# A change to a kernel

A Trainium2 kernel in raw Bass. Each change is traced through the code before it is run; then its result is given, and at the end why.

## The inputs

From the reference program:

~~~python
kernel_name = 'mk_prb_d1_jaxref_r8_f050e0'
~~~

The reference program's inputs, by name, type and shape:

~~~text
L0_attn_x: float32 [2, 1024, 128]
L0_attn_Wq: float32 [128, 128]
L0_attn_Wk: float32 [128, 128]
L0_attn_Wv: float32 [128, 128]
L0_attn_g_scale: float32 []
L0_ffn_g1: float32 [128]
L0_ffn_g2: float32 [128]
L0_ffn_wq: float32 [128, 128]
L0_ffn_wk: float32 [128, 32]
L0_ffn_wv: float32 [128, 32]
L0_ffn_wo: float32 [128, 128]
L0_ffn_gate: float32 [128, 4]
L0_ffn_w1: float32 [4, 128, 384]
L0_ffn_w2: float32 [4, 384, 128]
L0_ffn_w3: float32 [4, 128, 384]
~~~

## The kernel

This version passes the check below. Parts that the changes do not touch are left out, as marked.

~~~python
from contextlib import ExitStack
import concourse.bass as bass
from concourse import mybir
F32 = mybir.dt.float32
F32R = mybir.dt.float32r
ALU = mybir.AluOpType
ACT = mybir.ActivationFunctionType
AX = mybir.AxisListType
P = 128
BATCH, SEQ, DIM = 2, 1024, 128
TILES = BATCH * SEQ // P
SEQ_TILES = SEQ // P
CT = 4
CHUNKS = TILES // CT
CHUNK = CT * P
HEADS, KV_HEADS, HD = 16, 4, 8
GROUP = 4
GROUPS = HEADS // GROUP
ITERS = BATCH * GROUPS
EXPERTS, HIDDEN = 4, 384
HT = HIDDEN // P
QK_HEADS = 2 * HEADS
ROPE_HEADS = HEADS + KV_HEADS
GROUP_ROPE = GROUP + 1
QK_COLS, ROPE_COLS, V_COLS = 2 * DIM, ROPE_HEADS * HD, DIM + KV_HEADS * HD
# ... lines 26 to 29 left out
BANK = 512
HALVES = 2
HALF_COLS = HALVES * HD
PRODUCT_ROWS = 4 * HD
MAX_ROWS = PRODUCT_ROWS + 1
SHIFT_ROW = PRODUCT_ROWS + 1
SCORE_ROWS = 64
HEAD_ROWS = 64
COS_GROUP_COLS = GROUP * HALF_COLS
ROPE_GROUP_COLS = GROUP_ROPE * HALF_COLS
PAIRS = ((0, 1), (2, 3))
ALL = (0, 1, 2, 3)
COS, CAUSAL = 0, 1
ALL_STEPS = [(COS, half, j, pair, half * BANK, BANK) for half in range(2) for j in range(SEQ_TILES) for pair in PAIRS]
COS_STEPS = len(ALL_STEPS)
for _half in range(2):
    for _j in range((_half + 1) * CT):
        _q0 = max(_j * P, _half * BANK)
        _width = (_half + 1) * BANK - _q0
        ALL_STEPS += [(CAUSAL, _half, _j, heads, _q0, _width) for heads in ((ALL,) if _width <= 256 else PAIRS)]
STEPS = len(ALL_STEPS)
UNITS, UNIT_OF_STEP, LAST_STEP = [], [], []
for _n, _step in enumerate(ALL_STEPS):
    if UNITS and UNITS[-1] == _step[:3]:
        LAST_STEP[-1] = _n
    else:
        UNITS.append(_step[:3])
        LAST_STEP.append(_n)
    UNIT_OF_STEP.append(len(UNITS) - 1)
UNITS_AN_ITERATION = len(UNITS)
# ... lines 60 to 66 stand in the diff
    return kind == CAUSAL and half == j // CT
def unit_steps(iters):
    at = []
    for n in range(iters * UNITS_AN_ITERATION):
        it, u = divmod(n, UNITS_AN_ITERATION)
        last = it * STEPS + LAST_STEP[u]
        step = last + (3 if on_diagonal(u) else 2)
# ... lines 74 to 82 stand in the diff
             ((4, 512, 128, True), (6, 512, 384, True)), ((7, 512, 512, True),)]
MAX_JOBS = [(pair, fill) for fill in range(len(MAX_FILLS)) for pair in range(2)]
EARLY = 10
FIRST_JOBS = [("rope", 0, 0), ("rope", 0, 1)]
EARLY_STEPS = (30, 32, 34, 35, 41, 42, 46, 48, 49, 51)
MAX_STEPS = (8, 10, 12, 14, 16, 18, 19, 22)
FIRST_MAX_STEPS = (4, 5, 7, 8, 10, 11, 13, 14, 16, 17, 19, 20, 21, 22, 23, 25, 26, 27)
def jobs_of(it):
    more = it < ITERS - 1
    out = [(37, 0, ("out", it, 1)), (46, 0, ("out", it, 2))]
    if it == 0:
        out += [(step, 0, ("max", 0, n)) for n, step in enumerate(FIRST_MAX_STEPS)]
        out += [(24, 0, ("out", 0, 0)), (29, 0, ("neg_max", 0, 0)), (12, 0, ("rope", 1, 0)), (15, 0, ("rope", 1, 1))]
        out += [(step, 0, ("cos", 1, n)) for n, step in enumerate((28, 30))]
    else:
        out += [(step, 0, ("max", it, EARLY + n)) for n, step in enumerate(MAX_STEPS)]
# ... lines 99 to 105 left out
JOBS = [(-1, 0, job) for job in FIRST_JOBS]
# ... lines 107 to 110 left out
for _n, (_step, _place, _job) in enumerate(JOBS):
# ... lines 112 to 118 left out
    return max(_exps.get(bank, 0) for bank in banks), max(_fills.get(bank, 0) for bank in banks)
def _add_job(n):
    step, place, (kind, it, a) = JOBS[n]
# ... lines 122 to 131 left out
for _n in range(-1, END + 1):
    if 0 <= _n < ITERS * STEPS:
        _step = _n % STEPS
# ... lines 135 to 147 left out
def build(nc, x, wq_cos, wk_cos, wv_cos, g_scale, g1, g2, wq, wk, wv, wo, gate, w1, w2, w3,
          cos_table, sin_table, out):
    ctx = ExitStack()
    with ctx:
        def sb(name, shape, dt=F32):
            return ctx.enter_context(nc.sbuf_tensor(name, shape, dt))
        def sem(name):
            return ctx.enter_context(nc.semaphore(name))
        def rounded(ap):
            return ap.bitcast(F32R)
# ... lines 158 to 166 left out
        ident = sb("ident", [P, P])
        mask_q = sb("mask_q", [P, BANK])
        stat = sb("stat", [P, TILES, 6])
        s_mean, s_diff, s_var = sb("s_mean", [P, TILES]), sb("s_diff", [P, TILES]), sb("s_var", [P, TILES])
        roots = sb("roots", [P, 2, TILES])
        scales = sb("scales", [P, 2, TILES])
        parts_cos = sb("parts_cos", [P, TILES * QK_HEADS * HALF_COLS])
        parts_rope = sb("parts_rope", [P, TILES * ROPE_HEADS * HALF_COLS])
# ... lines 175 to 185 stand in the diff
        neg_piece = sb("neg_piece", [P, GROUP, SEQ_TILES, 2])
        neg_max = sb("neg_max", [P, GROUP, SEQ_TILES])
        neg_max_parts = sb("neg_max_parts", [P, P])
        out_t = sb("out_t", [P, SEQ])
# ... lines 190 to 192 left out
        probs = sb("probs", [P, PROB_SLOTS, GROUP, BANK])
        masked_scores = sb("masked_scores", [P, 2, BANK], mybir.dt.bfloat16)
# ... lines 195 to 206 left out
        rope_a_of_chunk = [part(start, CT * ROPE_COLS) for start in (5120, 6784)]
# ... lines 208 to 212 left out
        f_stage = [part(7168 + 512 * i, CHUNK) for i in range(2)]
        sum_sq = s_mean
        logits = sb("logits", [P, TILES, EXPERTS])
        g_exp, g_rank = sb("g_exp", [P, TILES, EXPERTS]), sb("g_rank", [P, TILES, EXPERTS])
# ... lines 217 to 223 stand in the diff
        def aux(fill):
            return ps[:, FILL_BANK[fill], :]
        def slot(n):
            return ps[:, SLOTS[SLOT[n]][0]:SLOTS[SLOT[n]][0] + 2, :]
# ... lines 228 to 233 left out
        constants_made = sem("constants_made")
        buffers_cleared = sem("buffers_cleared")
        rows_cleared = sem("rows_cleared")
        weights_scaled = sem("weights_scaled")
        cos_shift_steps = sem("cos_shift_steps")
# ... lines 239 to 245 left out
        q_and_k_copied = sem("q_and_k_copied")
# ... lines 247 to 253 left out
        rope_input_ready = sem("rope_input_ready")
        rope_steps = sem("rope_steps")
        first_halves = sem("first_halves")
        cos_halves = sem("cos_halves")
        rope_halves = sem("rope_halves")
        first_parts_in_psum = sem("first_parts_in_psum")
        first_parts_copied = sem("first_parts_copied")
        first_rows_in_psum = sem("first_rows_in_psum")
        first_rows_copied = sem("first_rows_copied")
        other_rows_copied = sem("other_rows_copied")
        choices_made = sem("choices_made")
        scores_ready = sem("scores_ready")
        probs_ready = sem("probs_ready")
# ... lines 267 to 286 left out
        def step_scores(n):
            kind, half, j, heads, q0, width = ALL_STEPS[n % STEPS]
            if len(heads) == 2:
                return slot(n)[:, :, 0:width]
            return slot(n)[:, :, 0:2 * width].rearrange("p i (a n) -> p i a n", a=2)
        def unit_probs(unit):
            return probs[:, unit % PROB_SLOTS, :, :]
        def step_probs(n):
            it, step = divmod(n, STEPS)
            kind, half, j, heads, q0, width = ALL_STEPS[step]
            lo = q0 - half * BANK
            to = unit_probs(it * UNITS_AN_ITERATION + UNIT_OF_STEP[step])
            if len(heads) == 2:
                return to[:, heads[0]:heads[0] + 2, lo:lo + width]
            return to[:, :, lo:lo + width].rearrange("p (a i) n -> p i a n", i=2)
        def halves_of(c):
# ... lines 303 to 315 stand in the diff
        @block.sync
        def _(sp):
            for c in range(CHUNKS):
# ... lines 319 to 321 left out
                sp.dma_start(dst, src).then_inc(x_landed[c], 16)
            sp.dma_start(g1_col[:, :], g1).then_inc(small_landed, 16)
            sp.dma_start(g2_col[:, :], g2).then_inc(small_landed, 16)
            sp.dma_start(g_col[:, :], g_scale).then_inc(small_landed, 16)
            sp.dma_start(cos_t[:, :], cos_table).then_inc(tables_landed, 16)
            sp.dma_start(sin_t[:, :], sin_table).then_inc(tables_landed, 16)
            sp.dma_start(w_o[:, :], wo).then_inc(rest_landed, 16)
            sp.dma_start(w_gate[:, 0:EXPERTS], gate).then_inc(rest_landed, 16)
            def copy_rows(signal, to, row, of, first, rows):
                sp.dma_start(to[row:row + rows, :], of[first:first + rows, :]).then_inc(signal, 16)
            def lay_out_queries(signal, to, of):
                for h in range(GROUP):
                    base, first = (h % 2) * HEAD_ROWS, h * HALF_COLS
                    copy_rows(signal, to[:, h // 2, :], base, of, first, HALF_COLS)
                    copy_rows(signal, to[:, h // 2, :], base + HALF_COLS, of, first, HALF_COLS)
            def lay_out_key(signal, to, base, of, first):
                copy_rows(signal, to, base, of, first, HALF_COLS)
                copy_rows(signal, to, base + HALF_COLS, of, first + HD, HD)
                copy_rows(signal, to, base + HALF_COLS + HD, of, first, HD)
            def lay_out_cos(it):
                sp.wait_ge(aux_read, fills_through("cos", it, 1))
                if it >= 2:
# ... lines 344 to 353 stand in the diff
            def lay_out_rope(it):
                sp.wait_ge(aux_read, fills_through("rope", it, 1))
                if it >= 2:
                    sp.wait_ge(scores_ready, (it - 1) * STEPS)
                if it < 2:
                    sp.wait_ge(rows_cleared, 2 * it + 2)
                for i in range(2):
                    lay_out_key(rope_laid[it % 2], k_causal_t[it % 2], i * HEAD_ROWS, parts_t["rope"], COS_GROUP_COLS)
                lay_out_queries(rope_laid[it % 2], q_causal_t[it % 2], parts_t["rope"])
            lay_out_rope(0)
            for it in range(ITERS):
                if it < ITERS - 1:
                    lay_out_rope(it + 1)
                if it == GROUPS:
                    sp.dma_start(w_1, w1.rearrange("e i h -> i e h")).then_inc(expert_weights_landed, 16)
                    sp.dma_start(w_3, w3.rearrange("e i h -> i e h")).then_inc(expert_weights_landed, 16)
                    sp.dma_start(w_2, w2.rearrange("e (h i) d -> i (e h) d", i=P)).then_inc(expert_weights_landed, 16)
                sp.wait_ge(aux_read, fills_through("neg_max", it, 0))
# ... lines 372 to 377 left out
            for c in range(CHUNKS):
                b, t0 = divmod(c * CT, SEQ_TILES)
                dst = out[b, t0 * P:(t0 + CT) * P, :].rearrange("(t p) d -> p t d", p=P)
                sp.wait_ge(experts_done["outputs_summed"], (c + 1) * EXPERTS + 2)
                sp.dma_start(dst, x_tok[:, c * CHUNK:(c + 1) * CHUNK].rearrange("p (t d) -> p t d", t=CT))\
                  .then_inc(experts_done["stored"], 16)
            sp.wait_ge(experts_done["stored"], 16 * CHUNKS)
        @block.gpsimd
        def _(pool):
            pool.memset(ident[:, :], 0.0).then_inc(constants_made, 1)
            pool.memset(mask_q[:, :], 0.0).then_inc(constants_made, 1)
            pool.wait_ge(constants_made, 2)
            pool.affine_select(out=ident[:, :], in_=ident[:, :], compare_op=ALU.not_equal, fill=1.0,
                               base=0, pattern=[[-1, P]], channel_multiplier=1).then_inc(constants_made, 1)
            diagonal = mask_q[:, BANK - P:BANK]
            pool.affine_select(out=diagonal, in_=diagonal, compare_op=ALU.is_ge, fill=MASKED,
                               base=0, pattern=[[-1, P]], channel_multiplier=1).then_inc(constants_made, 1)
# ... lines 395 to 403 left out
            pool.memset(v_causal_pad[1][:, :, HD:HD + 1], 1.0).then_inc(buffers_cleared, 1)
            pool.wait_ge(buffers_cleared, 9)
            def clear_rows(i):
# ... lines 407 to 425 stand in the diff
                pool.wait_ge(rope_input_ready, c + 1)
                if c:
                    pool.wait_ge(rope_steps, 4 * c)
                if c >= 2:
                    pool.wait_ge(rope_halves, c - 1)
                rope_in, rope_a = rope_in_of_chunk[c % 2], rope_a_of_chunk[c % 2]
                table = slice((c % 2) * CT * HD, (c % 2 + 1) * CT * HD)
                cos_c = cos_t[:, table].rearrange("p (t d) -> p t d", t=CT)
                sin_c = sin_t[:, table].rearrange("p (t d) -> p t d", t=CT)
                r_in = rope_in.rearrange("p (t h d) -> p t h d", t=CT, d=HD)
                r_a = rope_a.rearrange("p (t h d) -> p t h d", t=CT, d=HD)
                r_b = rope_b.rearrange("p (t h d) -> p t h d", t=CT, d=HD)
                half = HD // 2
                pool.tensor_tensor(r_a, r_in, cos_c.unsqueeze(2).to_broadcast([P, CT, ROPE_HEADS, HD]),
                                   ALU.mult).then_inc(rope_steps, 1)
                for to, of in ((0, half), (half, 0)):
                    pool.tensor_tensor(r_b[:, :, :, to:to + half], r_in[:, :, :, of:of + half],
                                       sin_c[:, :, to:to + half].unsqueeze(2)
# ... lines 444 to 454 stand in the diff
                    pool.wait_ge(value_units_done, (it - 1) * UNITS_AN_ITERATION)
                width = KV_HEADS * HD
                for t in range(SEQ_TILES):
                    at = (b * SEQ_TILES + t) * width + g * HD
                    ins = pool.tensor_copy(v_causal_pad[it % 2][:, t, 0:HD], v_causal[:, at:at + HD])
                ins.then_inc(v_causal_padded, 1)
            def pad_cos_values(it):
                b, g = it // GROUPS, it % GROUPS
                if it:
                    pool.wait_ge(value_units_done, (it - 1) * UNITS_AN_ITERATION + COS_UNITS)
                for t in range(SEQ_TILES):
                    at = (b * SEQ_TILES + t) * DIM + g * GROUP * HD
# ... lines 467 to 483 stand in the diff
                    kind, half, j = UNITS[u]
                    if j == 2 and it < ITERS - 1:
                        pad_causal_values(it + 1)
                        pad_cos_values(it + 1)
                    pool.wait_ge(probs_ready, it * STEPS + LAST_STEP[u] + 1)
                    triangle = unit_probs(it * UNITS_AN_ITERATION + u)[:, :, (j % CT) * P:(j % CT + 1) * P]
# ... lines 490 to 494 left out
                pool.tensor_tensor(x_heads, x_heads, att_cos[:, :, :], ALU.add).then_inc(ffn_in_done["cos_added"], 1)
# ... lines 496 to 502 left out
        def _(act):
# ... lines 504 to 511 left out
            act.wait_ge(constants_made, 4)
# ... lines 513 to 515 left out
            def copy_xt(c):
# ... lines 517 to 519 left out
                act.activation(xn_t[c % 2], ps[:, 6 + c % 2, :], ACT.Copy).then_inc(xt_ready, 1)
            def copy_projections(c):
# ... lines 522 to 524 left out
                unit = units_of_chunk[c % 2]
                act.activation(unit.rearrange("p (t n) -> p t n", t=CT), ps[:, 0:CT, 0:QK_COLS], ACT.Copy)\
                   .then_inc(q_and_k_copied, 1)
# ... lines 528 to 530 left out
                act.activation(v_cos[:, c * CHUNK:(c + 1) * CHUNK].rearrange("p (b t n) -> p b t n", b=2, t=2),
                               v_ps[:, :, :, 0:DIM], ACT.Copy).then_inc(v_copied, 1)
                act.wait_ge(q_and_k_copied, c + 1)
                act.wait_ge(norm_squares_ready, c)
                act.activation(squares, unit, ACT.Square).then_inc(squares_ready, 1)
# ... lines 536 to 538 left out
            def write_first_halves(c):
                cos_parts, rope_parts = halves_of(c)
                act.wait_ge(units_normalised, c + 1)
                act.activation(rounded(cos_parts[:, 0]), units_of_chunk[c % 2], ACT.Copy).then_inc(first_halves, 1)
                act.wait_ge(rope_steps, 4 * c + 4)
                rope_a = rope_a_of_chunk[c % 2]
                act.activation(rounded(rope_parts[:, 0]), rope_a.rearrange("p (h d) -> p h d", d=HD), ACT.Copy)\
                   .then_inc(first_halves, 1)
# ... lines 547 to 551 left out
                copy_projections(c)
                write_first_halves(c - 1)
                root_norms(c)
            for half in range(2):
# ... lines 556 to 564 stand in the diff
                it = n // STEPS
# ... lines 566 to 573 stand in the diff
                elif n == 2 * len(PAIRS):
                    act.wait_ge(cos_halves, CHUNKS)
                    act.wait_ge(rope_halves, CHUNKS - 1)
# ... lines 577 to 587 stand in the diff
                if c >= 2:
                    act.wait_ge(ffn_in_done["projected"], c - 1)
                act.activation(att_t[c % 2], ps[:, c % 2, :], ACT.Copy).then_inc(ffn_in_done["copied"], 1)
            def square(c):
# ... lines 592 to 596 left out
            act.wait_ge(value_units_done, ITERS * UNITS_AN_ITERATION)
# ... lines 598 to 609 left out
            act.wait_ge(gating_done["products"], CHUNKS)
            act.activation(att_t[0], ps[:, 7, :], ACT.Copy).then_inc(gating_done["logits_copied"], 1)
            act.wait_ge(gating_done["weight_steps"], 2)
            act.activation(g_exp[:, :, :], logits[:, :, :], ACT.Exp).then_inc(gating_done["logit_exps"], 1)
            for c in range(CHUNKS):
                for k in range(EXPERTS * HT):
                    act.wait_ge(experts_done["up_products"], c * (EXPERTS * HT) + (k + 1))
                    act.wait_ge(experts_done["hidden"], c * (EXPERTS * HT) + (k + 1))
                    act.activation(gated[k % 2], ps[:, k % 2, :], ACT.Silu).then_inc(experts_done["silus"], 1)
        @block.vector
        def _(dve):
# ... lines 621 to 632 left out
            dve.tensor_tensor(s_mean[:, :], stat[:, :, 1], stat[:, :, 4], ALU.add).then_inc(dve_steps_stats, 1)
            dve.tensor_tensor(s_diff[:, :], stat[:, :, 1], stat[:, :, 4], ALU.subtract).then_inc(dve_steps_stats, 1)
# ... lines 635 to 639 left out
            dve.tensor_scalar(s_mean[:, :], s_mean[:, :], 0.5, None, ALU.mult).then_inc(dve_steps_stats, 1)
# ... lines 641 to 648 left out
            def write_xn(c):
                for t in range(c * CT, (c + 1) * CT):
                    dve.tensor_scalar(xn[:, t * DIM:(t + 1) * DIM], x_tok[:, t * DIM:(t + 1) * DIM],
                                      s_mean[:, t:t + 1], scales[:, 0, t:t + 1],
                                      ALU.subtract, ALU.mult).then_inc(xn_made, 1)
            def read_projections(c):
                r1 = scales[:, 1, c * CT:(c + 1) * CT]
                dve.wait_ge(q_and_k_copied, c + 1)
# ... lines 657 to 659 left out
                dve.tensor_tensor(rope_in.rearrange("p (t n) -> p t n", t=CT), ps[:, 0:CT, QK_COLS:QK_COLS + ROPE_COLS],
                                  r1.unsqueeze(2).to_broadcast([P, CT, ROPE_COLS]), ALU.mult)\
                   .then_inc(rope_input_ready, 1)
# ... lines 663 to 665 left out
                dve.tensor_tensor(v_causal[:, c * width:(c + 1) * width].rearrange("p (b t n) -> p b t n", b=2, t=2),
                                  v_ps[:, :, :, DIM:V_COLS],
                                  r1.rearrange("p (b t) -> p b t", b=2).unsqueeze(3)
                                  .to_broadcast([P, 2, 2, KV_HEADS * HD]), ALU.mult).then_inc(v_read, 1)
                dve.wait_ge(squares_ready, c + 1)
                dve.tensor_reduce(norms, squares.rearrange("p (h d) -> p h d", d=HD), AX.X, ALU.add)\
                   .then_inc(norm_squares_ready, 1)
            def normalise_units(c):
# ... lines 674 to 676 left out
                inv_q, inv_k = [inv_norms.rearrange("p (g w h) -> p w g h", w=2, h=GROUP)[:, w] for w in range(2)]
                dve.tensor_scalar(inv_q, inv_q, 1.0 / NORM_EPS, g_col[:, :], ALU.min, ALU.mult).then_inc(dve_steps_proj, 1)
                dve.tensor_scalar(inv_k, inv_k, 1.0 / NORM_EPS, None, ALU.min).then_inc(dve_steps_proj, 1)
                dve.wait_ge(dve_steps_proj, 3 * c + 3)
# ... lines 681 to 686 stand in the diff
                dve.tensor_tensor(rounded(cos_parts[:, 1]), units_of_chunk[c % 2], cos_parts[:, 0], ALU.subtract)\
                   .then_inc(cos_halves, 1)
            def empty_max(m, it, head, fill):
                at = 0
# ... lines 691 to 693 left out
                for t, key, keys, diagonal in MAX_FILLS[fill]:
                    to, scores = neg_piece[:, head, t, key // BANK:key // BANK + 1], aux(m)[:, at:at + keys]
                    if diagonal:
                        ins = dve.tensor_tensor_reduce(
                            out=masked_scores[:, head % 2, at:at + keys], in0=scores, in1=mask_q[:, BANK - keys:BANK],
                            scale=-1.0, scalar=BIG, op0=ALU.add, op1=ALU.min, accum_out=to)
                    else:
                        ins = dve.tensor_reduce(to, scores, AX.X, ALU.max, negate=True)
                    at += keys
                ins.then_inc(aux_read, 1)
            def normalise(m, it, which):
                b, g = it // GROUPS, it % GROUPS
                half = which % 2
# ... lines 707 to 718 left out
                dve.tensor_tensor(dst.rearrange("p t (h d) -> p t h d", h=GROUP), o[:, :, :, 0:HD],
                                  recip[:, which % 2, :, :].unsqueeze(3).to_broadcast([P, CT, GROUP, HD]),
                                  ALU.mult).then_inc(aux_read, 1)
            recips = [0]
            def empty_banks(n):
                kind, it, a = JOBS[n][2]
                m = FIRST_FILL[n]
                if kind in ("cos", "rope"):
                    rows = 2 * COS_GROUP_COLS if kind == "cos" else ROPE_GROUP_COLS
# ... lines 728 to 734 stand in the diff
                    dve.tensor_copy(rounded(parts_t[kind][0:rows, a * BANK:(a + 1) * BANK]), aux(m)[0:rows, :])\
                       .then_inc(aux_read, 1)
                elif kind == "neg_max":
                    if it >= 1:
# ... lines 739 to 741 left out
                elif kind == "max":
# ... lines 743 to 749 left out
            def shift_of_maxima(read, it):
# ... lines 751 to 757 left out
                dve.tensor_copy(rounded(halves[:, 0]), neg_max[:, :, :]).then_inc(neg_max_steps, 1)
# ... lines 759 to 761 left out
            def copy_sums(n):
                it, u = divmod(n, UNITS_AN_ITERATION)
                kind, half, j = UNITS[u]
                which = 2 * kind + half
                dve.wait_ge(value_units_done, n + 1)
                if kind == CAUSAL:
                    dve.wait_ge(aux_filled, fills_through("out", it, half))
                elif it:
                    dve.wait_ge(aux_filled, fills_through("out", it - 1, 2 + half))
                dve.tensor_copy(out_t[:, half * BANK:(half + 1) * BANK], acc).then_inc(sums_copied, 1)
# ... lines 772 to 775 left out
            dve.tensor_scalar(q_cols, q_cols, g1_col[:, :], float(HD) ** -0.5, ALU.mult, ALU.mult)\
               .then_inc(weights_scaled, 1)
            dve.tensor_scalar(k_cols, k_cols, g1_col[:, :], None, ALU.mult).then_inc(weights_scaled, 1)
            dve.tensor_scalar(w_v[:, DIM:V_COLS], w_v[:, DIM:V_COLS], g1_col[:, :], None, ALU.mult)\
               .then_inc(weights_scaled, 1)
            for c in range(1, CHUNKS):
                write_xn(c)
            dve.tensor_scalar(neg_abs_g[:, :], g_col[:, :], -1.0, None, ALU.mult).then_inc(cos_shift_steps, 1)
            dve.wait_ge(cos_shift_steps, 1)
            dve.tensor_tensor(neg_abs_g[:, :], neg_abs_g[:, :], g_col[:, :], ALU.min).then_inc(cos_shift_steps, 1)
# ... lines 786 to 810 stand in the diff
                chunk = slice(c * CHUNK, (c + 1) * CHUNK)
                dve.wait_ge(ffn_in_done["projected"], c + 1)
                dve.tensor_tensor(xn[:, chunk], xn[:, chunk], ps[:, 2 + c % 2, :], ALU.add)\
                   .then_inc(ffn_in_done["residual"], 1)
            def sum_squares(c):
                dve.wait_ge(ffn_in_done["squares"], c + 1)
                dve.tensor_reduce(sum_sq[:, c * CT:(c + 1) * CT], f_stage[c % 2].rearrange("p (t d) -> p t d", t=CT),
                                  AX.X, ALU.add).then_inc(ffn_in_done["squares_summed"], 1)
# ... lines 819 to 881 left out
            def add_expert(c, e):
# ... lines 883 to 885 left out
                for t in range(CT):
                    acc_t = x_tok[:, c * CHUNK + t * DIM:c * CHUNK + (t + 1) * DIM]
                    at = (c * CT + t) * EXPERTS + e
# ... lines 889 to 892 left out
            for c in range(CHUNKS):
                for e in range(EXPERTS):
                    for h in range(HT):
# ... lines 896 to 899 left out
                        dve.tensor_tensor(hidden[e % 2][:, h, :], gated[k % 2], ps[:, 2 + k % 2, :], ALU.mult)\
# ... lines 901 to 903 left out
                    if e:
                        add_expert(c, e - 1)
                add_expert(c, EXPERTS - 1)
# ... lines 907 to 912 stand in the diff
                    pe.wait_ge(xt_ready, c - 1)
                for t in range(CT):
                    at = (c * CT + t) * DIM
                    ins = pe.transpose(ps[:, 6 + c % 2, t * P:(t + 1) * P], xn[:, at:at + DIM], ident[:, :])
# ... lines 917 to 922 stand in the diff
                              start=True, stop=True)
                pe.wait_ge(v_read, c)
                for t in range(CT):
# ... lines 926 to 934 stand in the diff
                m = FIRST_FILL[n]
                exps, fills = FILL_READ[m]
                if kind == "max":
                    exps, fills = max(exps, FILL_READ[m + 1][0]), max(fills, FILL_READ[m + 1][1])
                if exps:
                    pe.wait_ge(probs_ready, exps)
                if fills:
                    pe.wait_ge(aux_read, fills)
                if kind == "max":
# ... lines 944 to 946 left out
                    at = 0
                    for t, key, keys, diagonal in MAX_FILLS[fill]:
                        at += keys
                        for i in range(2):
                            rows = slice(i * HEAD_ROWS, i * HEAD_ROWS + MAX_ROWS)
# ... lines 952 to 965 left out
                elif kind == "rope":
                    for t in range(CT):
                        at = (b * SEQ_TILES + a * CT + t) * ROPE_HEADS * HALF_COLS + g * ROPE_GROUP_COLS
                        ins = pe.transpose(aux(m)[0:ROPE_GROUP_COLS, t * P:(t + 1) * P],
                                           parts_rope[:, at:at + ROPE_GROUP_COLS], ident[:, :])
                elif kind == "neg_max":
                    ins = pe.transpose(aux(m)[:, 0:P], neg_max_parts[:, :], ident[:, :])
                else:
                    for t in range(CT):
                        lo = (a % 2 * CT + t) * P
                        ins = pe.transpose(aux(m)[:, t * P:(t + 1) * P], out_t[:, lo:lo + P], ident[:, :])
                ins.then_inc(aux_filled, 1)
            def score_step(n):
                it = n // STEPS
                kind, half, j, heads, q0, width = ALL_STEPS[n % STEPS]
                if n % STEPS == 0:
# ... lines 982 to 990 stand in the diff
                if exps:
                    pe.wait_ge(probs_ready, exps)
                if fills:
                    pe.wait_ge(aux_read, fills)
                for h in heads:
# ... lines 996 to 1002 stand in the diff
                    at = a * width if len(heads) == GROUP else 0
                    ins = pe.matmul(slot(n)[:, i, at:at + width], rounded(keys[:, j * P:(j + 1) * P]),
                                    rounded(queries[:, q0:q0 + width]), start=True, stop=True, skip_group_check=True)
                ins.then_inc(scores_ready, 1)
            def value_unit(n):
                it, u = divmod(n, UNITS_AN_ITERATION)
                kind, half, j = UNITS[u]
                pe.wait_ge(probs_ready, it * STEPS + LAST_STEP[u] + 1)
                if j == 0:
                    if n:
                        pe.wait_ge(sums_copied, it * 4 + 2 * kind + half)
                    if half == 0:
                        pe.wait_ge(v_causal_padded if kind == CAUSAL else v_cos_padded, it + 1)
                if on_diagonal(u):
                    pe.wait_ge(masked_zeroed, it * MASKS + j + 1)
                lo = (j % CT) * P if on_diagonal(u) else 0
                for h in range(GROUP):
                    v = v_causal_pad[it % 2][:, j, :] if kind == CAUSAL else v_cos_pad[:, j, h, :]
                    ins = pe.matmul(acc[32 * h:32 * h + 32, lo:], v, unit_probs(n)[:, h, lo:],
                                    start=j == 0, stop=True, skip_group_check=True)
                ins.then_inc(value_units_done, 1)
            warm_up(EARLY_WARM_UP, 5)
# ... lines 1025 to 1031 left out
            pe.wait_ge(rope_halves, 2)
            for n in range(len(FIRST_JOBS)):
                fill_banks(n)
            pe.wait_ge(cos_halves, 2)
            for half in range(2):
                pe.wait_ge(aux_read, half + 1)
# ... lines 1038 to 1053 stand in the diff
                if n < ITERS * STEPS:
# ... lines 1055 to 1062 stand in the diff
                if c >= 2:
                    pe.wait_ge(ffn_in_done["copied"], c - 1)
                for t in range(CT):
                    ins = pe.transpose(ps[:, c % 2, t * P:(t + 1) * P], att_causal[:, c * CT + t, :], ident[:, :])
                ins.then_inc(ffn_in_done["transposed"], 1)
            def project_out(c):
# ... lines 1069 to 1071 left out
                for t in range(CT):
                    ins = pe.matmul(ps[:, 2 + c % 2, t * DIM:(t + 1) * DIM], att_t[c % 2][:, t * P:(t + 1) * P],
# ... lines 1074 to 1077 left out
            pe.wait_ge(probs_ready, ITERS * STEPS)
# ... lines 1079 to 1094 left out
            def gate(c):
                pe.wait_ge(gating_done["copied"], c + 1)
                pe.matmul(ps[32 * c:32 * c + 32, 7, :], w_gate[:, :], xf_t[:, c * CHUNK:(c + 1) * CHUNK],
                          start=True, stop=True, skip_group_check=True).then_inc(gating_done["products"], 1)
# ... lines 1099 to 1161 left out
~~~

## The check

Each version is built for the chip and then run in the instruction-level simulator with its race detector on. The run must end, and the outputs must be finite and agree with the reference within bounds. A version can fail by a data race, a semaphore race, a deadlock, NaN or inf, wrong values, a read of memory that it has not written, or a refusal by the build. The simulator fills memory that was never written with NaN and refuses most reads of bytes that still belong to an earlier tile. The race detector takes semaphore waits and drains, with what follows from them, as order. Queue order serves between TensorE's matmuls and transposes, except in the row-tile case below; on another engine it does not order a compute instruction's write after an earlier compute instruction's read, whatever the distance. It also counts as data races, when nothing orders them, two engines on one PSUM bank and 32-partition quadrant, reads included; two matmuls from different row tiles of one tiling mode into one bank and quadrant; and two Pool instructions in which different Q7 cores both read or both write the same 16 partitions, the cores being counted from each operand's start partition. A wait on an engine's compute instruction covers its earlier compute instructions. Most reads of SBUF or PSUM bytes last written under another tensor's name are refused, padding included.

## Change 1, to the kernel above

~~~diff
--- before.py
+++ after.py
@@ -60,7 +60,7 @@
 COS_UNITS = sum(u[0] == COS for u in UNITS)
 MASKS = SEQ_TILES
 PROB_SLOTS = 4
-EARLY_WARM_UP, WARM_UP = 28, 4
+EARLY_WARM_UP, BETWEEN_CHUNKS, WARM_UP = 28, 6, 6
 LAST_OF_HALF = [n for n, u in enumerate(UNITS) if n + 1 == len(UNITS) or UNITS[n + 1][:2] != u[:2]]
 def on_diagonal(unit):
     kind, half, j = UNITS[unit]
@@ -74,9 +74,14 @@
         if n:
             step = max(step, at[-1] + (3 if UNITS[u][2] == 0 else 1))
         at.append(step)
+    for n, (kind, half, j) in enumerate(UNITS * iters):
+        if kind == CAUSAL and j == half * CT + 2:
+            at[n] = at[n + 1]
     return at
 UNIT_STEP = unit_steps(ITERS)
-UNITS_AT = {step: n for n, step in enumerate(UNIT_STEP)}
+UNITS_AT = {}
+for _n, _step in enumerate(UNIT_STEP):
+    UNITS_AT.setdefault(_step, []).append(_n)
 END = UNIT_STEP[-1] + 1
 MAX_FILLS = [((4, 0, 512, False),), ((5, 0, 512, False),), ((6, 0, 512, False),), ((7, 0, 512, False),),
              ((0, 0, 128, True), (2, 0, 384, True)), ((1, 0, 256, True), (5, 512, 256, True)), ((3, 0, 512, True),),
@@ -175,11 +180,12 @@
         v_cos = sb("v_cos", [P, TILES * DIM])
         v_causal = sb("v_causal", [P, TILES * KV_HEADS * HD])
         q_cos_t = [sb(f"q_cos_t{i}", [P, 2, SEQ]) for i in range(2)]
-        k_cos_t = [sb(f"k_cos_t{i}", [P, SEQ]) for i in range(2)]
+        k_cos_t = [sb(f"k_cos_t{i}", [P, 2, SEQ]) for i in range(2)]
         q_causal_t = [sb(f"q_causal_t{i}", [P, 2, SEQ]) for i in range(2)]
         k_causal_t = [sb(f"k_causal_t{i}", [P, SEQ]) for i in range(2)]
         parts_t = {n: sb(f"parts_t_{n}", [P, SEQ]) for n in ("cos", "rope")}
-        choose_q, choose_k = sb("choose_q", [P, 2, P]), sb("choose_k", [P, P])
+        choose = sb("choose", [P, 4, P])
+        rest_of_q, rest_of_k = sb("rest_of_q", [P, 1]), sb("rest_of_k", [P, 1])
         neg_max_t = sb("neg_max_t", [2 * GROUP * SEQ_TILES, P])
         v_cos_pad = sb("v_cos_pad", [P, SEQ_TILES, GROUP, 32])
         v_causal_pad = [sb(f"v_causal_pad{i}", [P, SEQ_TILES, 32]) for i in range(2)]
@@ -217,7 +223,7 @@
         g_cmp = sb("g_cmp", [P, 6, TILES])
         comb = sb("comb", [P, TILES * EXPERTS])
         neg_abs_g = sb("neg_abs_g", [P, 1])
-        cos_shift = sb("cos_shift", [P, 1])
+        cos_shift, shift_parts, shift_rows = sb("cos_shift", [P, 1]), sb("shift_parts", [P, 2]), sb("shift_rows", [P, 2])
         unused = sb("unused", [P, 3])
         ps = ctx.enter_context(nc.psum_tensor("ps", [P, 8, BANK], F32))
         acc = ps[:, 4, :]
@@ -303,13 +309,11 @@
             width_cos, width_rope = CT * QK_HEADS * HALF_COLS, CT * ROPE_HEADS * HALF_COLS
             return [flat[:, c * width:(c + 1) * width].rearrange("p (h s d) -> p s h d", s=HALVES, d=HD)
                     for flat, width in ((parts_cos, width_cos), (parts_rope, width_rope))]
-        def cos_row(h):
-            return (h % 2 * 2 + h // 2) * PRODUCT_ROWS
         def cos_parts_of(it, a, t):
             at = ((it // GROUPS * SEQ_TILES + a * CT + t) * GROUPS + it % GROUPS) * 2 * COS_GROUP_COLS
             return parts_cos[:, at:at + 2 * COS_GROUP_COLS]
         def first_rows(i, half):
-            to = (q_cos_t[0][:, 0, :], q_cos_t[0][:, 1, :], k_cos_t[0])[i]
+            to = (q_cos_t, k_cos_t)[i // 2][0][:, i % 2, :]
             return rounded(to[:, half * BANK:(half + 1) * BANK])
         def rope_columns(c):
             return w_qk[:, QK_COLS:].rearrange("p (g c) -> p g c", g=GROUPS)[:, :, c]
@@ -344,10 +348,11 @@
                     sp.wait_ge(scores_ready, (it - 2) * STEPS + COS_STEPS)
                 signal = cos_laid[it % 2]
                 if it == 1:
-                    sp.wait_ge(rows_cleared, 5)
+                    sp.wait_ge(rows_cleared, 6)
                 for h in range(GROUP):
-                    first = cos_row(h)
-                    lay_out_key(signal, k_cos_t[it % 2], first, parts_t["cos"], COS_GROUP_COLS + h * HALF_COLS)
+                    first = h % 2 * HEAD_ROWS
+                    lay_out_key(signal, k_cos_t[it % 2][:, h // 2, :], first, parts_t["cos"],
+                                COS_GROUP_COLS + h * HALF_COLS)
                     for i in range(2):
                         copy_rows(signal, q_cos_t[it % 2][:, h // 2, :], first + i * HALF_COLS, parts_t["cos"],
                                   h * HALF_COLS, HALF_COLS)
@@ -407,19 +412,22 @@
                 pool.memset(q_causal_t[i][:, :, :], 0.0).then_inc(rows_cleared, 1)
                 pool.memset(k_causal_t[i][:, :], 1.0).then_inc(rows_cleared, 1)
             clear_rows(0)
-            pool.memset(choose_q[:, :, :], 0.0).then_inc(choices_made, 1)
+            pool.memset(choose[:, :, :], 0.0).then_inc(choices_made, 1)
+            pool.memset(rest_of_k[:, :], 0.0).then_inc(choices_made, 1)
             pool.wait_ge(constants_made, 4)
-            pool.wait_ge(choices_made, 1)
+            pool.wait_ge(choices_made, 2)
+            for i in range(2):
+                pool.memset(rest_of_k[i * HEAD_ROWS + PRODUCT_ROWS:(i + 1) * HEAD_ROWS, :], 1.0).then_inc(choices_made, 1)
             for a in range(2):
                 ones_q = ident[:, 2 * a * HALF_COLS:2 * (a + 1) * HALF_COLS].rearrange("p (i s) -> p i s", i=2)
-                to_q = choose_q[:, a, :].rearrange("p (i a r) -> p i a r", i=2, a=2)[:, :, a, :]
+                to_q = choose[:, a, :].rearrange("p (i r) -> p i r", i=2)
                 for first in (0, HALF_COLS):
                     pool.tensor_copy(rounded(to_q[:, :, first:first + HALF_COLS]), ones_q).then_inc(choices_made, 1)
                 ones_k = ident[:, COS_GROUP_COLS + 2 * a * HALF_COLS:COS_GROUP_COLS + 2 * (a + 1) * HALF_COLS]
                 ones_k = ones_k.rearrange("p (i s) -> p i s", i=2)
-                to_k = choose_k[:, :].rearrange("p (i a r) -> p i a r", i=2, a=2)[:, :, a, :]
+                to_k = choose[:, 2 + a, :].rearrange("p (i r) -> p i r", i=2)
                 for to, of in ((to_k[:, :, 0:HALF_COLS], ones_k), (to_k[:, :, HALF_COLS:HALF_COLS + HD], ones_k[:, :, HD:]),
-                               (to_k[:, :, HALF_COLS + HD:], ones_k[:, :, 0:HD])):
+                               (to_k[:, :, HALF_COLS + HD:PRODUCT_ROWS], ones_k[:, :, 0:HD])):
                     pool.tensor_copy(rounded(to), of).then_inc(choices_made, 1)
             pool.wait_ge(tables_landed, 32)
             def rotate(c):
@@ -444,11 +452,6 @@
                                        .to_broadcast([P, CT, ROPE_HEADS, half]), ALU.mult).then_inc(rope_steps, 1)
                 pool.wait_ge(rope_steps, 4 * c + 3)
                 pool.tensor_tensor(rope_a, rope_a, rope_b, ALU.add).then_inc(rope_steps, 1)
-            def write_second_rope_halves(c):
-                rope_parts, rope_a = halves_of(c)[1], rope_a_of_chunk[c % 2]
-                pool.wait_ge(first_halves, 2 * c + 2)
-                pool.tensor_tensor(rounded(rope_parts[:, 1]), rope_a.rearrange("p (h d) -> p h d", d=HD), rope_parts[:, 0],
-                                   ALU.subtract).then_inc(rope_halves, 1)
             def pad_causal_values(it):
                 b, g = it // GROUPS, it % GROUPS
                 if it >= 2:
@@ -467,17 +470,17 @@
                     one = v_cos[:, at:at + GROUP * HD].rearrange("p (h d) -> p h d", h=GROUP)
                     ins = pool.tensor_copy(v_cos_pad[:, t, :, 0:HD], one)
                 ins.then_inc(v_cos_padded, 1)
-            rotate(0)
-            for c in range(1, CHUNKS):
+            for c in range(CHUNKS):
                 rotate(c)
-                write_second_rope_halves(c - 1)
             pool.wait_ge(v_copied, 2)
             pool.wait_ge(v_read, 2)
             pad_cos_values(0)
-            write_second_rope_halves(CHUNKS - 1)
             pad_causal_values(0)
             clear_rows(1)
-            pool.memset(q_cos_t[1][:, :, :], 0.0).then_inc(rows_cleared, 1)
+            pool.wait_ge(cos_shift_steps, 9)
+            pool.tensor_copy(rounded(q_cos_t[1][:, :, :]), rest_of_q[:, :].unsqueeze(2).to_broadcast([P, 2, SEQ]))\
+                .then_inc(rows_cleared, 1)
+            pool.memset(k_cos_t[1][:, :, :], 1.0).then_inc(rows_cleared, 1)
             for it in range(ITERS):
                 b, g = it // GROUPS, it % GROUPS
                 for u in (u for u in range(UNITS_AN_ITERATION) if on_diagonal(u)):
@@ -556,9 +559,12 @@
                 act.wait_ge(first_parts_in_psum, half + 1)
                 act.activation(rounded(parts_t["cos"][:, half * BANK:(half + 1) * BANK]), ps[:, 6 + half, :], ACT.Copy)\
                    .then_inc(first_parts_copied, 1)
-            for i in range(3):
+            act.wait_ge(cos_shift_steps, 9)
+            act.wait_ge(choices_made, 14)
+            for i in range(4):
                 act.wait_ge(first_rows_in_psum, i + 1)
-                act.activation(first_rows(i, 0), ps[:, 5 + i, :], ACT.Copy).then_inc(first_rows_copied, 1)
+                act.activation(first_rows(i, 0), ps[:, 4 + i, :], ACT.Identity, bias=(rest_of_q, rest_of_k)[i // 2][:, :])\
+                   .then_inc(first_rows_copied, 1)
             load_table(0, ACT.Exp)
             write_first_halves(CHUNKS - 1)
             for n in range(ITERS * STEPS):
@@ -566,8 +572,6 @@
                 number = it * UNITS_AN_ITERATION + UNIT_OF_STEP[n % STEPS]
                 if number >= PROB_SLOTS and (n % STEPS == 0 or UNIT_OF_STEP[n % STEPS - 1] != UNIT_OF_STEP[n % STEPS]):
                     act.wait_ge(value_units_done, number - PROB_SLOTS + 1)
-                if n == 0:
-                    act.wait_ge(cos_shift_steps, 3)
                 if n == len(PAIRS):
                     act.wait_ge(cos_halves, CHUNKS - 1)
                     act.wait_ge(rope_steps, 4 * (CHUNKS - 1))
@@ -577,11 +581,7 @@
                 elif n == 3 * len(PAIRS):
                     act.wait_ge(rope_halves, CHUNKS)
                 act.wait_ge(scores_ready, n + 1)
-                if ALL_STEPS[n % STEPS][0] == COS:
-                    act.activation(step_probs(n), step_scores(n), ACT.Exp, bias=cos_shift[:, :])\
-                       .then_inc(probs_ready, 1)
-                else:
-                    act.activation(step_probs(n), step_scores(n), ACT.Exp).then_inc(probs_ready, 1)
+                act.activation(step_probs(n), step_scores(n), ACT.Exp).then_inc(probs_ready, 1)
             load_table(1, ACT.Sqrt)
             def copy_attention(c):
                 act.wait_ge(ffn_in_done["transposed"], c + 1)
@@ -681,6 +681,11 @@
                 unit_h = units_of_chunk[c % 2].rearrange("p (h d) -> p h d", d=HD)
                 dve.tensor_tensor(unit_h, unit_h, inv_norms.unsqueeze(2).to_broadcast([P, CT * QK_HEADS, HD]),
                                   ALU.mult).then_inc(units_normalised, 1)
+            def write_second_rope_halves(c):
+                rope_parts, rope_a = halves_of(c)[1], rope_a_of_chunk[c % 2]
+                dve.wait_ge(first_halves, 2 * c + 2)
+                dve.tensor_tensor(rounded(rope_parts[:, 1]), rope_a.rearrange("p (h d) -> p h d", d=HD), rope_parts[:, 0],
+                                   ALU.subtract).then_inc(rope_halves, 1)
             def write_second_cos_halves(c):
                 cos_parts = halves_of(c)[0]
                 dve.wait_ge(first_halves, 2 * c + 1)
@@ -728,7 +733,7 @@
                     if kind == "rope" and it >= 1:
                         dve.wait_ge(rope_laid[(it - 1) % 2], ((it - 1) // 2 + 1) * LAID["rope"])
                     if kind == "cos" and it == 1:
-                        dve.wait_ge(first_rows_in_psum, 6)
+                        dve.wait_ge(first_rows_in_psum, 8)
                     elif kind == "cos":
                         dve.wait_ge(cos_laid[(it - 1) % 2], it // 2 * LAID["cos"])
                     dve.wait_ge(aux_filled, m + 1)
@@ -786,25 +791,44 @@
             dve.wait_ge(cos_shift_steps, 2)
             dve.tensor_scalar(cos_shift[:, :], neg_abs_g[:, :], COS_BOUND, 0.0, ALU.add, ALU.min)\
                .then_inc(cos_shift_steps, 1)
+            dve.wait_ge(constants_made, 4)
+            for s in range(HALVES):
+                dve.tensor_tensor(shift_rows[:, s:s + 1], ident[:, SHIFT_ROW + s:SHIFT_ROW + s + 1],
+                                  ident[:, HEAD_ROWS + SHIFT_ROW + s:HEAD_ROWS + SHIFT_ROW + s + 1], ALU.add)\
+                   .then_inc(cos_shift_steps, 1)
+            dve.wait_ge(cos_shift_steps, 5)
+            dve.tensor_copy(rounded(shift_parts[:, 0:1]), cos_shift[:, :]).then_inc(cos_shift_steps, 1)
+            dve.wait_ge(cos_shift_steps, 6)
+            dve.tensor_tensor(rounded(shift_parts[:, 1:2]), cos_shift[:, :], shift_parts[:, 0:1], ALU.subtract)\
+               .then_inc(cos_shift_steps, 1)
+            dve.wait_ge(cos_shift_steps, 7)
+            dve.tensor_tensor(shift_rows[:, :], shift_rows[:, :], shift_parts[:, :], ALU.mult).then_inc(cos_shift_steps, 1)
+            dve.wait_ge(cos_shift_steps, 8)
+            dve.tensor_tensor(rest_of_q[:, :], shift_rows[:, 0:1], shift_rows[:, 1:2], ALU.add).then_inc(cos_shift_steps, 1)
             read_projections(0)
             normalise_units(0)
             for c in range(1, CHUNKS):
                 read_projections(c)
                 write_second_cos_halves(c - 1)
+                write_second_rope_halves(c - 1)
                 normalise_units(c)
                 if c == 2:
                     for n in range(len(FIRST_JOBS)):
                         empty_banks(n)
             write_second_cos_halves(CHUNKS - 1)
-            for i in range(3):
-                dve.wait_ge(first_rows_in_psum, 4 + i)
-                dve.tensor_copy(first_rows(i, 1), ps[:, 5 + i, :]).then_inc(other_rows_copied, 1)
+            write_second_rope_halves(CHUNKS - 1)
+            dve.wait_ge(choices_made, 14)
+            for i in range(4):
+                dve.wait_ge(first_rows_in_psum, 5 + i)
+                dve.tensor_scalar(first_rows(i, 1), ps[:, 4 + i, :], (rest_of_q, rest_of_k)[i // 2][:, :], None, ALU.add)\
+                   .then_inc(other_rows_copied, 1)
             dve.wait_ge(buffers_cleared, 9)
             for n in range(END + 1):
                 for job in JOBS_AT.get((n, 0), []):
                     empty_banks(job)
-                if n in UNITS_AT and UNITS_AT[n] % UNITS_AN_ITERATION in LAST_OF_HALF:
-                    copy_sums(UNITS_AT[n])
+                for unit in UNITS_AT.get(n, []):
+                    if unit % UNITS_AN_ITERATION in LAST_OF_HALF:
+                        copy_sums(unit)
                 for job in JOBS_AT.get((n, 1), []):
                     empty_banks(job)
             def add_attention(c):
@@ -907,6 +931,9 @@
         @block.tensor
         def _(pe):
             pe.wait_ge(constants_made, 4)
+            def warm_up(products, wait_bank):
+                for _ in range(products):
+                    pe.matmul(ps[:, wait_bank, 0:P], ident[:, :], ident[:, :], start=True, stop=True)
             def transpose_xn(c):
                 pe.wait_ge(xn_made, CT * c + CT)
                 if c >= 2:
@@ -917,6 +944,8 @@
                 ins.then_inc(xt_in_psum, 1)
             def project_chunk(c):
                 pe.wait_ge(xt_ready, c + 1)
+                if c:
+                    warm_up(BETWEEN_CHUNKS, 6 + c % 2)
                 pe.wait_ge(rope_input_ready, c)
                 for t in range(CT):
                     pe.matmul(ps[:, t, 0:QK_COLS + ROPE_COLS], xn_t[c % 2][:, t * P:(t + 1) * P], w_qk[:, :],
@@ -926,9 +955,6 @@
                     v_out = ps[:, 4 + t // 2, (t % 2) * V_COLS:(t % 2 + 1) * V_COLS]
                     ins = pe.matmul(v_out, xn_t[c % 2][:, t * P:(t + 1) * P], w_v[:, :], start=True, stop=True)
                 ins.then_inc(projected, 1)
-            def warm_up(products, wait_bank):
-                for _ in range(products):
-                    pe.matmul(ps[:, wait_bank, 0:P], ident[:, :], ident[:, :], start=True, stop=True)
             def fill_banks(n):
                 kind, it, a = JOBS[n][2]
                 b, g = it // GROUPS, it % GROUPS
@@ -982,9 +1008,9 @@
                     if it:
                         pe.wait_ge(cos_laid[it % 2], (it + 1) // 2 * LAID["cos"])
                     else:
-                        pe.wait_ge(first_rows_copied, 3)
-                if n == FIRST_MAX_STEPS[0]:
-                    pe.wait_ge(other_rows_copied, 3)
+                        pe.wait_ge(first_rows_copied, 4)
+                if n == 3:
+                    pe.wait_ge(other_rows_copied, 4)
                 if n % STEPS == COS_STEPS:
                     pe.wait_ge(neg_max_laid, (it + 1) * LAID["neg_max"])
                 exps, fills = STEP_READ[n]
@@ -996,7 +1022,7 @@
                     i, a = h % 2, h // 2
                     if kind == COS:
                         rows = slice(i * HEAD_ROWS, (i + 1) * HEAD_ROWS)
-                        keys, queries = k_cos_t[it % 2][rows, :], q_cos_t[it % 2][rows, a, :]
+                        keys, queries = k_cos_t[it % 2][rows, a, :], q_cos_t[it % 2][rows, a, :]
                     else:
                         rows = slice(i * HEAD_ROWS, i * HEAD_ROWS + SCORE_ROWS)
                         keys, queries = k_causal_t[it % 2][rows, :], q_causal_t[it % 2][rows, a, :]
@@ -1038,16 +1064,19 @@
                 for t in range(CT):
                     ins = pe.transpose(ps[:, 6 + half, t * P:(t + 1) * P], cos_parts_of(0, half, t), ident[:, :])
                 ins.then_inc(first_parts_in_psum, 1)
-            pe.wait_ge(choices_made, 11)
+            pe.wait_ge(choices_made, 14)
             pe.wait_ge(v_read, CHUNKS)
             pe.wait_ge(first_parts_copied, 2)
             for half in range(2):
-                for i, choice in enumerate((choose_q[:, 0, :], choose_q[:, 1, :], choose_k[:, :])):
+                for i in range(4):
                     if half:
                         pe.wait_ge(first_rows_copied, i + 1)
-                    pe.matmul(ps[:, 5 + i, :], rounded(choice), rounded(parts_t["cos"][:, half * BANK:(half + 1) * BANK]),
-                              start=True, stop=True).then_inc(first_rows_in_psum, 1)
-            warm_up(WARM_UP, 4)
+                    pe.matmul(ps[:, 4 + i, :], rounded(choose[:, i, :]),
+                              rounded(parts_t["cos"][:, half * BANK:(half + 1) * BANK]), start=True, stop=True)\
+                      .then_inc(first_rows_in_psum, 1)
+            pe.wait_ge(q_and_k_copied, CHUNKS)
+            pe.wait_ge(rope_input_ready, CHUNKS)
+            warm_up(WARM_UP, 3)
             pe.wait_ge(rope_input_ready, CHUNKS)
             pe.wait_ge(buffers_cleared, 9)
             for n in range(END + 1):
@@ -1055,8 +1084,8 @@
                     score_step(n)
                 for job in JOBS_AT.get((n, 0), []):
                     fill_banks(job)
-                if n in UNITS_AT:
-                    value_unit(UNITS_AT[n])
+                for unit in UNITS_AT.get(n, []):
+                    value_unit(unit)
                 for job in JOBS_AT.get((n, 1), []):
                     fill_banks(job)
             def transpose_attention(c):
~~~

### Trace

1. The hunks in order.
- Constants: `BETWEEN_CHUNKS = 6`, `WARM_UP` 4 to 6.
- `unit_steps`: some CAUSAL units are delayed to the step of the next unit; `UNITS_AT` holds lists.
- Buffers: `k_cos_t` becomes `[P, 2, SEQ]`; `choose` replaces `choose_q`/`choose_k`; new `rest_of_q`, `rest_of_k`, `shift_parts`, `shift_rows`.
- `cos_row` removed; `first_rows` serves four targets.
- `lay_out_cos`: `rows_cleared` 6, rows at `h % 2 * HEAD_ROWS`.
- Pool: fills `choose` and `rest_of_k`, `choices_made`.
- Pool: `write_second_rope_halves` moves to DVE; new fills of `q_cos_t[1]`, `k_cos_t[1]`.
- ACT: four first-row copies from banks 4 to 7 with a bias; Exp loses its bias and a wait.
- DVE: shift chain on `cos_shift_steps`, four copies from banks 4 to 7, `copy_sums` over lists.
- PE: warm-up into bank `6 + c % 2`, waits on `first_rows_copied` 4 and `other_rows_copied` 4 at `n == 3`, key indexing, four choice matmuls, warm-up into bank 3.

2. Counts. `choices_made`: 2 memsets, 2 partial memsets, 2 × (2 + 3) copies = 14, the total, as ACT, DVE and PE wait. The Pool wait for 2 stands before the third increment. `rows_cleared`: 2 + 2 + 1 + 1 = 6. `first_rows_in_psum`: 8. `cos_shift_steps`: 3 + 2 + 1 + 1 + 1 + 1 = 9, each reader behind a wait for its producer's count. `lay_out_cos` issues 3 + 2 DMAs a head as before, so `LAID["cos"]` holds. All agree.

3. The two new memsets `rest_of_k[i * HEAD_ROWS + PRODUCT_ROWS:(i + 1) * HEAD_ROWS, :]` cover partitions 32 to 63 and 96 to 127, with no wait between them. Do different Q7 cores write the same 16 partitions? Counted from each start partition, cores 0 and 1 serve both, but the partitions are disjoint. The full memset of `rest_of_k` writes partitions 32 to 47 with core 2, the partial one with core 0; `pool.wait_ge(choices_made, 2)` orders that pair. The copies into `choose` all start at partition 0 and write disjoint columns. Closed.

4. Values. `HALF_COLS` = 16, `PRODUCT_ROWS` = 32, `SHIFT_ROW` = 33. `to_q` splits 128 columns into i = 2, r = 64; columns 0:16 and 16:32 of each half get identity columns, 32:64 stay zero. `to_k` fills 0:16, 16:24, 24:32. `rest_of_q` is the high part of the shift on partitions 33 and 97, the low part on 34 and 98, zero elsewhere; `rest_of_k` is 1 on 32 to 63 and 96 to 127. The 64-row product is the score plus the shift. For buffer 1 the Pool writes the broadcast and ones, and the DMAs overwrite rows 0 to 31 and 64 to 95 after `rows_cleared` 6. Buffer 0 keeps its upper rows from the biased copies, which write all 128 partitions in both halves. Head h reads rows `(h % 2) * 64` of plane `h // 2` on both sides, matching `choose[:, a]` with i = h % 2.

5. The removed ACT wait `cos_shift_steps` 3 is replaced by 9 earlier, and Exp no longer reads `cos_shift`. The bias `rest_of_q` is an SBUF `[128, 1]` pointer, which the Trainium skill's "ScalarE: Activation LUTs" allows, with identity named in every table set. DVE reads `rest_of_q` as a pointer scalar long after its own write, with waits on `first_rows_in_psum` 5, which follows PE's wait on `first_rows_copied` 1, which follows ACT's wait for 9. Ordered.

6. `write_second_rope_halves(c - 1)` on DVE waits for `first_halves` 2c. ACT gives it after `rope_steps` 4c, from `rotate(c - 1)`, which needs `rope_input_ready` c and, for c − 1 ≥ 2, `rope_halves` c − 2; DVE has issued both earlier. `rotate(2)` overwrites `rope_a[0]` after `rope_halves` 1, which follows `first_halves` 2, covering both readers. `rotate(3)` needs `rope_halves` 2, given in trip c = 2. No cycle. The Pool's removed wait on `first_halves` 8 guarded only that block's operands.

7. `warm_up(6, 6 + c % 2)` follows `xt_ready` c + 1, so `copy_xt(c)` has finished reading that bank. For c = 1 the next reader, `copy_xt(3)`, waits on lines left out for a later transpose; matmuls complete in program order per "TensorE: Matmul & The Clock Gate". The step ends without a conflict in the printed lines.

8. Bank 4 in the choice matmuls holds V projections. DVE's read is covered by `pe.wait_ge(v_read, CHUNKS)`. ACT's `v_copied` read precedes the copies that raise `first_parts_copied` 2, and a wait on them covers earlier compute instructions of that engine. Half 1 waits `first_rows_copied` i + 1 per bank. DVE reads bank 4 + i after `first_rows_in_psum` 5 + i, hence after ACT's read. `warm_up(WARM_UP, 3)` follows `q_and_k_copied` 4 and `rope_input_ready` 4, the readers of banks 0 to 3.

9. DVE's reads of banks 4 to 7 against the main loop. Unit 0 has `LAST_STEP` 1 and runs at step 3; `score_step(3)` comes first and waits `other_rows_copied` 4, which protects `acc` in bank 4. The first fill job is at step 4. Steps 0 to 2 write `slot(n)`; `SLOTS` is left out. The old wait sat at n = 4 with banks 5 to 7 being read, so those steps' slots are not shown to reach them; steps 0 to 3 read key columns 0 to 255 only, half 0.

10. Delayed units. 32 COS steps, 16 COS units. CAUSAL half 0: j0 steps 32, 33; j1 34, 35; j2 36; j3 37. Half 1: j0 to j5 steps 38 to 49; j6 50; j7 51. Unit steps: u15 33, u16 36, u17 38, u18 39, u19 40, u20 43, u21 44, u22 45, u23 47, u24 50, u25 52, u26 53, u27 54. The condition `j == half * CT + 2` picks u18 (to 40) and u26 (to 54). Does the probs slot close a cycle? Unit 22 reuses u18's slot; its first step is 42, and ACT waits there for `value_units_done` 19. PE issues u18 at step 40 after `score_step(40)`. ACT at step 40 (u21) waits for 18, given by u17 at step 38. At step 38 (u20) it needs 17, u16 at 36. For u26 at 54, which is step 2 of the next iteration: ACT at step 52 (unit 28) needs 25, step 54 (unit 29) needs 26 from u25 at 52, step 56 needs u26. `score_step(54)` depends only on earlier Exps. No cycle. u18 and u19 run in order, and `copy_sums` still fires for u19 at 40 and u27 at 54; `END` is unchanged. In the last iteration the steps past 416 run value units only.

11. Space. Growth per partition: `k_cos_t` 8192 bytes, `choose` 512, small columns. The total cannot be formed; several buffers are left out. `parts_cos` 32 KiB, `parts_rope` 20, `probs` 32, the q and k tiles 56 leave room for the rest.

12. Weighing. No certain fault appears. Possible ones, in order: a build check on the new plain `memset` of `k_cos_t[1]` read as float32r, which matches the form of `clear_rows`; a bank overlap through the unseen `SLOTS`; precision of the shift, which is split in two parts. The riskiest new access is DVE reading bank 4 before the first value matmul, closed by `if n == 3: pe.wait_ge(other_rows_copied, 4)`. The version is expected to pass.

Verdict before the run: it passes the check (chance of passing: 72 in 100).

### Result

The version failed with a data race.

~~~text
RaceCondition: Serialization hazard (Pool instruction with Q7 core 0 writing SBUF partitions 32-47 then Pool instruction with Q7 core 2 writing SBUF partitions 32-47): the earlier instruction is Pool instruction #23 and engine Pool is only synchronized with Pool instructions through #22 when the current instruction issues; two Q7 cores both reading, or both writing, the same 16 SBUF partitions at the same time can corrupt data and hang the Pool engine (seen on trn2 hardware). Make the Pool engine wait for the earlier instruction's completion before it issues the current one.
Earlier instruction:
I-425 :  PL Memset wait:S[choices_made]>=2 out=[dt.float32@rest_of_k_set+32:[[1, 32], [1, 1]]] mode=Const constant=1065353216  update:S[choices_made]++1
Current instruction:
I-427 :  PL TensorCopy out=[dt.float32r@choose_set:[[512, 128], [64, 2], [1, 16]]] in=[dt.float32@ident_set:[[128, 128], [1, 32]]]  update:S[choices_made]++1
~~~

## Why change 1 failed

Another version passed the same check. Against the failing version:

~~~diff
--- before.py
+++ after.py
@@ -418,6 +418,7 @@
             pool.wait_ge(choices_made, 2)
             for i in range(2):
                 pool.memset(rest_of_k[i * HEAD_ROWS + PRODUCT_ROWS:(i + 1) * HEAD_ROWS, :], 1.0).then_inc(choices_made, 1)
+                pool.wait_ge(choices_made, 3 + i)
             for a in range(2):
                 ones_q = ident[:, 2 * a * HALF_COLS:2 * (a + 1) * HALF_COLS].rearrange("p (i s) -> p i s", i=2)
                 to_q = choose[:, a, :].rearrange("p (i r) -> p i r", i=2)
~~~

The rule is in the check and in the message: two unordered Pool instructions may not have different Q7 cores writing the same 16 partitions, cores being counted from each operand's start partition. Tensor and columns play no part.

I-425 is the `i = 0` trip of `pool.memset(rest_of_k[i * HEAD_ROWS + PRODUCT_ROWS:(i + 1) * HEAD_ROWS, :], 1.0)`. It starts at partition 32, so core 0 writes 32-47. I-427, the first `pool.tensor_copy` into `choose`, starts at partition 0, so core 2 writes 32-47. The last wait, `pool.wait_ge(choices_made, 2)`, stands before both. The `i = 1` memset likely meets the same copy on 96-127; the message does not name that pair. The passing kernel had such copies, but no printed Pool write beside them started off partition 0.

The repair, `pool.wait_ge(choices_made, 3 + i)`, waits for 3 and then 4, each memset's completion, before the copies issue. That is real order, not a silenced check.

The message reports corruption and hangs on trn2. The Trainium skill's "GPSIMD Engine Reference" agrees that consecutive Pool instructions are no barrier between cores.

The trace in hindsight. Step 3 went wrong. It applied the core rule to memset against memset and to the full memset against the partial one, and it even placed core 0 on partitions 32 to 47. It then ended: "The copies into `choose` all start at partition 0 and write disjoint columns. Closed." That compares the copies only with each other. The pair of partial memset and following copy was never tested. A different tensor does not separate them, since the check's rule names partitions only.

The printed code showed it: no `wait_ge` stands between the `for i in range(2)` memsets and the first `pool.tensor_copy`, which spans all 128 partitions and so puts core 2 on 32-47.

Step 12's "No certain fault appears" falls with step 3. The counts of steps 2, 10 and 11 recount correctly. Step 10's remark that the steps past 416 run value units only is too strong, since the printed loops also run any `JOBS_AT` jobs up to `END`; it has no part in this failure. The three possible faults of step 12 concern code that the passing version leaves unchanged, and none tripped the check there.

To carry over. When a change adds a Pool instruction whose operand starts at a partition other than 0, map cores to partitions from that start and compare it with every Pool instruction up to the next covering wait, whatever tensor that instruction writes. A following 128-partition Pool write needs a wait that covers the offset write, or an explicit drain, to pass this check.
